# LightGCN scores kernel: regrouped rating transposes, split degree broadcast, and user-factor splitting moved to the Vector engine

A Trainium2 kernel in raw Bass, reviewed for correctness before it was run.

## The reference

~~~python
import numpy as np
import jax
import jax.numpy as jnp
def _softmax(x, axis=-1):
    return jax.nn.softmax(x, axis=axis)
def _gelu(x):
    return jax.nn.gelu(x, approximate=True)
def _silu(x):
    return jax.nn.silu(x)
def _sigmoid(x):
    return jax.nn.sigmoid(x)
def _layernorm(x, axis=-1, eps=1e-05):
    m = jnp.mean(x, axis=axis, keepdims=True)
    v = jnp.var(x, axis=axis, keepdims=True)
    return (x - m) / jnp.sqrt(v + eps)
def _scatter_add(tgt, idx, src, axis=0):
    return tgt.at[idx].add(src)
def _segment_sum(src, seg, n):
    return jax.ops.segment_sum(src, seg, n)
kernel_name = 'mk_rec_standalone_d1_rec_r8_f21417'
def setup_inputs(seed: int=0):
    np.random.seed(seed)
    _w = jnp.asarray
    def _rec_inputs():
        import jax
        import jax.numpy as jnp
        _rk = jax.random.key(seed)
        r_user_item_matrix = jax.random.uniform(jax.random.fold_in(_rk, 1), (2048, 750), jnp.float32, 0.0, 1)
        r_user_emb = -2.51807e-05 + 0.0199885 * jax.random.normal(jax.random.fold_in(_rk, 2), (2048, 64), jnp.float32)
        return (r_user_item_matrix, r_user_emb)
    r_user_item_matrix, r_user_emb = _rec_inputs()
    def _L0_rec_setup():
        import jax, jax.numpy as jnp
        import numpy as np
        U, I, F, H = (1000, 750, 128, 64)
        key = jax.random.key(seed)
        ks = jax.random.split(key, 7)
        return {'user_item_matrix': jax.random.uniform(ks[0], (U, I), dtype=jnp.float32), 'item_feature_matrix': jax.random.normal(ks[1], (I, F), dtype=jnp.float32), 'user_emb': jax.random.normal(ks[2], (U, H), dtype=jnp.float32) * 0.02, 'feat_w': jax.random.normal(ks[3], (F, H), dtype=jnp.float32) * (1.0 / np.sqrt(F)), 'feat_b': jax.random.normal(ks[4], (H,), dtype=jnp.float32) * 0.01, 'gcn_w': jax.random.normal(ks[5], (H, H), dtype=jnp.float32) * (1.0 / np.sqrt(H)), 'gcn_b': jax.random.normal(ks[6], (H,), dtype=jnp.float32) * 0.01}
    _L0_rec_all = _L0_rec_setup()
    _L0_rec_in = {k: v for k, v in _L0_rec_all.items() if k in ('item_feature_matrix', 'feat_w', 'feat_b', 'gcn_w', 'gcn_b')}
    del _L0_rec_all
    return {'r_user_item_matrix': r_user_item_matrix, 'r_user_emb': r_user_emb, 'L0_rec_item_feature_matrix': _L0_rec_in['item_feature_matrix'], 'L0_rec_feat_w': _L0_rec_in['feat_w'], 'L0_rec_feat_b': _L0_rec_in['feat_b'], 'L0_rec_gcn_w': _L0_rec_in['gcn_w'], 'L0_rec_gcn_b': _L0_rec_in['gcn_b']}
def reference(r_user_item_matrix, r_user_emb, L0_rec_item_feature_matrix, L0_rec_feat_w, L0_rec_feat_b, L0_rec_gcn_w, L0_rec_gcn_b):
    import jax
    import jax.numpy as jnp
    def _L0_rec_ref(user_item_matrix, item_feature_matrix, user_emb, feat_w, feat_b, gcn_w, gcn_b):
        import jax, jax.numpy as jnp
        import numpy as np
        U, I, F, H = (1000, 750, 128, 64)
        R = user_item_matrix
        d_u = jnp.clip(1.0 + R.sum(axis=1), 1e-08) ** (-0.5)
        d_i = jnp.clip(1.0 + R.sum(axis=0), 1e-08) ** (-0.5)
        item_feats = item_feature_matrix @ feat_w + feat_b
        fu = d_u[:, None] * user_emb
        fi = d_i[:, None] * item_feats
        support_u = d_u[:, None] * (fu + R @ fi)
        support_i = d_i[:, None] * (fi + R.T @ fu)
        user_out = support_u @ gcn_w + gcn_b
        item_out = support_i @ gcn_w + gcn_b
        return user_out @ item_out.T
    y = _L0_rec_ref(r_user_item_matrix, L0_rec_item_feature_matrix, r_user_emb, L0_rec_feat_w, L0_rec_feat_b, L0_rec_gcn_w, L0_rec_gcn_b)
    return y
_drawn_inputs = setup_inputs
def setup_inputs(seed=0):
    import zlib
    import numpy as np
    out = dict(_drawn_inputs(seed))
    spreads = {}
    factors = {}
    for name, (base, spread) in spreads.items():
        noise = np.random.default_rng([zlib.crc32(name.encode()), seed]).standard_normal(out[name].shape)
        drawn = base * np.exp(spread * noise) if base else spread * noise
        out[name] = jnp.asarray(drawn.astype(out[name].dtype))
    for name, factor in factors.items():
        out[name] = (out[name] * factor).astype(out[name].dtype)
    return out
~~~

## The kernel before

This version passed the check below.

~~~python
from contextlib import ExitStack
import concourse.bass as bass
from concourse import mybir
def lightgcn_scores(
    nc: bass.Bass,
    ratings: bass.AP,
    user_emb: bass.AP,
    user_emb_T: bass.AP,
    item_feat_T: bass.AP,
    small: bass.AP,
    scores: bass.AP,
):
    f32, f32r = mybir.dt.float32, mybir.dt.float32r
    ALU, ACT, AX = mybir.AluOpType, mybir.ActivationFunctionType, mybir.AxisListType
    P = 128
    USERS, ITEMS = ratings.shape
    H = user_emb.shape[1]
    TILES = USERS // P
    CHUNKS = 6
    IC = ITEMS // CHUNKS
    HALF = ITEMS // 2
    HPAD = HALF + 1
    UNITS = 4
    UW = USERS // UNITS // 2
    LOADS = [(0, 1), (1, 1)] + [(t, 2) for t in range(2, TILES, 2)]
    NL = len(LOADS)
    STORES = [(t, 1) for t in range(4)] + [(t, 2) for t in range(4, TILES - 2, 2)] + [(t, 1) for t in (TILES - 2, TILES - 1)]
    FLOOR = 1e-8
    R_dram = ratings.rearrange("(p t) i -> p t i", p=P)
    E_dram = user_emb.rearrange("(p t) h -> p t h", p=P)
    Y_dram = scores.rearrange("(p t) i -> p t i", p=P)
    def load_of(tile):
        return next(n for n, (t, k) in enumerate(LOADS) if t <= tile < t + k)
    with ExitStack() as ctx:
        def sb(name, shape, dt=f32):
            return ctx.enter_context(nc.sbuf_tensor(name, shape, dt))
        def sem(name):
            return ctx.enter_context(nc.semaphore(name))
        R = sb("R", [P, TILES, ITEMS])
        RT = sb("RT", [IC, CHUNKS, USERS])
        Y = sb("Y", [P, TILES, ITEMS])
        S = sb("S", [P, small.shape[1]])
        E = sb("E", [P, TILES, H])
        ET = sb("ET", [P, UNITS, UW])
        FT = sb("FT", [P, ITEMS])
        WD = sb("WD", [P, P])
        ident, WW, fwT = S[:, 0:P], S[:, P:2 * P], S[0:H, 2 * P:3 * P]
        gb, fb = S[:, 3 * P:3 * P + 1], S[0:H, 3 * P + 1:3 * P + 2]
        FW = sb("FW", [P, 2 * H])
        X = sb("X", [IC, CHUNKS, H])
        half_neg = sb("half_neg", [P, TILES])
        rsum = sb("rsum", [P, TILES])
        rdeg = sb("rdeg", [P, TILES])
        du = sb("du", [P, TILES])
        duE = sb("duE", [P, TILES, H])
        csum = sb("csum", [IC, CHUNKS, NL])
        cdeg = sb("cdeg", [IC, CHUNKS])
        cdeg1 = sb("cdeg1", [IC, CHUNKS])
        di = sb("di", [IC, CHUNKS])
        diX = sb("diX", [IC, CHUNKS, 2, H])
        DU = sb("DU", [P, UNITS, UW])
        DI = sb("DI", [P, 2, HALF])
        duT = sb("duT", [TILES, P])
        diT = sb("diT", [CHUNKS, IC])
        duET = sb("duET", [P, UNITS, UW])
        AG = sb("AG", [P, 2, HALF])
        us = sb("us", [P, 2, UW])
        vs = sb("vs", [P, 2, HALF])
        UO = sb("UO", [P, UNITS, 2, UW], f32r)
        Vh = sb("Vh", [P, 2, HPAD], f32r)
        Vl = sb("Vl", [P, 2, HPAD], f32r)
        PB = [ctx.enter_context(nc.psum_tensor(f"PB{i}", [P, 2, 512], f32)) for i in range(4)]
        s_load = [sem(f"s_load{n}") for n in range(NL)]
        s_small, s_feat, s_E, s_ET = (sem(f"s_{n}") for n in ("small", "feat", "E", "ET"))
        s_wd0, s_wd, s_exp, s_pads = sem("s_wd0"), sem("s_wd"), sem("s_exp"), sem("s_pads")
        s_fw_mm, s_fw, s_x_mm, s_x = (sem(f"s_{n}") for n in ("fw_mm", "fw", "x_mm", "x"))
        s_rsum, s_rdeg, s_du, s_duE = (sem(f"s_{n}") for n in ("rsum", "rdeg", "du", "duE"))
        s_T, s_RT = sem("s_T"), sem("s_RT")
        s_cdeg, s_di, s_diX = sem("s_cdeg"), sem("s_di"), sem("s_diX")
        s_duT_mm, s_duT, s_du_out, s_DU, s_duET = (sem(f"s_{n}") for n in ("duT_mm", "duT", "du_out", "DU", "duET"))
        s_diT_mm, s_diT, s_di_out, s_DI = (sem(f"s_{n}") for n in ("diT_mm", "diT", "di_out", "DI"))
        s_A, s_AG, s_V = sem("s_A"), sem("s_AG"), sem("s_V")
        s_B, s_us, s_uhi, s_ulo = (sem(f"s_{n}") for n in ("B", "us", "uhi", "ulo"))
        s_vs, s_vhi, s_vlo = (sem(f"s_{n}") for n in ("vs", "vhi", "vlo"))
        s_C, s_Y, s_stored = sem("s_C"), [sem("s_Y0"), sem("s_Y1")], sem("s_stored")
        di_dram = nc.dram_tensor("di_rows", (CHUNKS, IC), f32, kind="Internal").ap()
        du_dram = nc.dram_tensor("du_rows", (TILES, P), f32, kind="Internal").ap()
        block = ctx.enter_context(nc.Block())
        def by(t):
            return t % 2
        TURN = [1, 0] * (TILES // 2)
        def moved(t):
            return TURN[:t + 1].count(TURN[t])
        SCORES = [3, 0, 2] * 4 + [1, 3, 0, 2]
        BETWEEN = [(1, [4, 5]), None, (2, [0, 1, 2]), None, (2, [3, 4, 5]), None,
                   (3, [0, 1]), None, (3, [2, 3]), (3, [4, 5])]
        UNIT_AFTER = {t: q for t, (q, chunks) in enumerate(w or (0, [0]) for w in BETWEEN)
                      if chunks[-1] == CHUNKS - 1}
        @block.sync
        def _(sp):
            sp.dma_start(S[:, :], small).then_inc(s_small, 16)
            for n, (t, k) in enumerate(LOADS):
                sp.dma_start(R[:, t:t + k, :], R_dram[:, t:t + k, :]).then_inc(s_load[n], 16)
                if n == 1:
                    sp.dma_start(E[:, :, :], E_dram).then_inc(s_E, 16)
                    sp.dma_start(FT[:, :], item_feat_T).then_inc(s_feat, 16)
            sp.dma_start(ET[:, :, :], user_emb_T.rearrange("p (q n) -> p q n", q=UNITS)).then_inc(s_ET, 16)
            sp.wait_ge(s_duT, 1)
            sp.dma_start(du_dram, duT[:, :]).then_inc(s_du_out, 16)
            sp.wait_ge(s_du_out, 16)
            by_half = du_dram.rearrange("(q h j) p -> h q (j p)", q=UNITS, h=2)
            for h in range(2):
                sp.dma_start(DU[H * h:H * h + H, :, :],
                             by_half[h:h + 1].to_broadcast([H, UNITS, UW])).then_inc(s_DU, 16)
            for t, k in STORES:
                for e in range(2):
                    if TURN[:t + k].count(e):
                        sp.wait_ge(s_Y[e], TURN[:t + k].count(e))
                sp.dma_start(Y_dram[:, t:t + k, :], Y[:, t:t + k, :]).then_inc(s_stored, 16)
            sp.wait_ge(s_stored, 16 * len(STORES))
        def move_scores(eng, copy, t):
            eng.wait_ge(s_C, t + 1)
            copy(Y[:, t, :].rearrange("p (b i) -> p b i", b=2),
                 PB[SCORES[t]][:, :, 0:HALF]).then_inc(s_Y[TURN[t]], 1)
        @block.scalar
        def _(act):
            for g, (t, k) in enumerate(LOADS):
                for c in range(CHUNKS):
                    act.wait_ge(s_T, CHUNKS * g + c + 1)
                    nc.scalar.activation(RT[:, c, t * P:(t + k) * P], PB[1 + c // 2][0:IC, c % 2, 0:k * P],
                                         ACT.Identity, accum_out=csum[:, c, g:g + 1]).then_inc(s_RT, 1)
            def user_high(q):
                act.wait_ge(s_us, q + 1)
                for h in range(2):
                    rows = slice(H * h, H * h + H)
                    nc.scalar.activation(UO[rows, q, h, :], us[rows, q % 2, :], ACT.Identity,
                                         bias=gb[rows, :]).then_inc(s_uhi, 1)
            act.wait_ge(s_diT, 1)
            act.dma_start(di_dram, diT[:, :]).then_inc(s_di_out, 16)
            act.wait_ge(s_di_out, 16)
            act.dma_start(DI[:, :, :], di_dram.rearrange("(o b c) i -> o b (c i)", o=1, b=2)
                          .to_broadcast([P, 2, HALF])).then_inc(s_DI, 16)
            for b in range(2):
                act.wait_ge(s_vs, b + 1)
                nc.scalar.activation(Vh[:, b, 0:HALF], vs[:, b, :], ACT.Identity, bias=gb[:, :]).then_inc(s_vhi, 1)
            user_high(0)
            for t in range(TILES):
                if TURN[t] == 1:
                    move_scores(act, nc.scalar.copy, t)
                if t in UNIT_AFTER:
                    user_high(UNIT_AFTER[t])
        @block.gpsimd
        def _(pool):
            nc.gpsimd.memset(half_neg[:, :], -0.5).then_inc(s_exp, 1)
            nc.gpsimd.memset(WD[:, :], 0.0).then_inc(s_wd0, 1)
            pool.wait_ge(s_small, 16)
            pool.wait_ge(s_wd0, 1)
            for h in range(2):
                b = slice(H * h, H * h + H)
                nc.gpsimd.tensor_copy(WD[b, b], WW[b, b]).then_inc(s_wd, 1)
            pool.wait_ge(s_wd, 2)
            pool.wait_ge(s_exp, 1)
            pool.wait_ge(s_E, 16)
            for n, (t, k) in enumerate(LOADS):
                pool.wait_ge(s_rdeg, n + 1)
                if n >= 1:
                    pool.wait_ge(s_duE, n)
                nc.gpsimd.tensor_tensor(du[:, t:t + k], rdeg[:, t:t + k], half_neg[:, t:t + k],
                                        ALU.pow).then_inc(s_du, 1)
                pool.wait_ge(s_du, n + 1)
                nc.gpsimd.tensor_tensor(duE[:, t:t + k, :], E[:, t:t + k, :],
                                        du[:, t:t + k].unsqueeze(2).to_broadcast([P, k, H]),
                                        ALU.mult).then_inc(s_duE, 1)
            pool.wait_ge(s_duE, NL)
            pool.wait_ge(s_cdeg, 2)
            nc.gpsimd.tensor_tensor(di[:, :], cdeg1[:, :], half_neg[0:IC, 0:CHUNKS], ALU.pow).then_inc(s_di, 1)
            pool.wait_ge(s_di, 1)
            pool.wait_ge(s_ET, 16)
            pool.wait_ge(s_DU, 32)
            for q in range(UNITS):
                if q >= 1:
                    pool.wait_ge(s_duET, q)
                nc.gpsimd.tensor_tensor(duET[:, q, :], ET[:, q, :], DU[:, q, :], ALU.mult).then_inc(s_duET, 1)
        @block.vector
        def _(dve):
            nc.vector.memset(Vh[:, :, HALF:HPAD].bitcast(f32), 0.0).then_inc(s_pads, 1)
            nc.vector.memset(Vl[:, :, HALF:HPAD].bitcast(f32), 0.0).then_inc(s_pads, 1)
            def degrees(n):
                t, k = LOADS[n]
                dve.wait_ge(s_load[n], 16)
                nc.vector.reduce_sum(rsum[:, t:t + k], R[:, t:t + k, :], AX.X).then_inc(s_rsum, 1)
                dve.wait_ge(s_rsum, n + 1)
                nc.vector.tensor_scalar(rdeg[:, t:t + k], rsum[:, t:t + k], 1.0, FLOOR,
                                        ALU.add, ALU.max).then_inc(s_rdeg, 1)
            degrees(0)
            dve.wait_ge(s_fw_mm, 1)
            nc.vector.tensor_copy(FW[:, :], PB[0][:, 0, 0:2 * H]).then_inc(s_fw, 1)
            degrees(1)
            dve.wait_ge(s_fw, 1)
            dve.wait_ge(s_x_mm, 1)
            nc.vector.tensor_tensor(X[:, :, :], PB[3][0:IC, 1, 0:CHUNKS * H].rearrange("p (c h) -> p c h", c=CHUNKS),
                                    FW[0:IC, H:2 * H].unsqueeze(1).to_broadcast([IC, CHUNKS, H]),
                                    ALU.add).then_inc(s_x, 1)
            for n in range(2, NL):
                degrees(n)
            dve.wait_ge(s_duT_mm, 1)
            nc.vector.tensor_copy(duT[:, :], PB[1][0:TILES, 0, 0:P]).then_inc(s_duT, 1)
            dve.wait_ge(s_RT, NL * CHUNKS)
            nc.vector.reduce_sum(cdeg[:, :], csum[:, :, :], AX.X).then_inc(s_cdeg, 1)
            dve.wait_ge(s_cdeg, 1)
            nc.vector.tensor_scalar(cdeg1[:, :], cdeg[:, :], 1.0, FLOOR, ALU.add, ALU.max).then_inc(s_cdeg, 1)
            dve.wait_ge(s_di, 1)
            dve.wait_ge(s_x, 1)
            for a in range(2):
                nc.vector.tensor_tensor(diX[:, :, a, :], X[:, :, :],
                                        di[:, :].unsqueeze(2).to_broadcast([IC, CHUNKS, H]),
                                        ALU.mult).then_inc(s_diX, 1)
            dve.wait_ge(s_diT_mm, 1)
            nc.vector.tensor_copy(diT[:, :], PB[3][0:CHUNKS, 1, 0:IC]).then_inc(s_diT, 1)
            dve.wait_ge(s_A, 1)
            for b in range(2):
                nc.vector.tensor_copy(AG[:, b, :], PB[0][:, b, 0:HALF]).then_inc(s_AG, 1)
            def user_scaled(q):
                dve.wait_ge(s_B, q + 1)
                if q == 0:
                    dve.wait_ge(s_DU, 32)
                if q >= 2:
                    dve.wait_ge(s_uhi, 2 * q - 2)
                nc.vector.tensor_tensor(us[:, q % 2, :], PB[1][:, q % 2, UW * (q // 2):UW * (q // 2) + UW],
                                        DU[:, q, :], ALU.mult).then_inc(s_us, 1)
            def user_low(q):
                dve.wait_ge(s_us, q + 1)
                for h in range(2):
                    dve.wait_ge(s_uhi, 2 * q + h + 1)
                    rows, other = slice(H * h, H * h + H), slice(H - H * h, 2 * H - H * h)
                    nc.vector.scalar_tensor_tensor(out=UO[other, q, h, :], in0=us[rows, q % 2, :],
                                                   scalar=gb[rows, :], in1=UO[rows, q, h, :].bitcast(f32),
                                                   op0=ALU.add, op1=ALU.subtract).then_inc(s_ulo, 1)
            dve.wait_ge(s_small, 16)
            dve.wait_ge(s_DI, 16)
            for b in range(2):
                dve.wait_ge(s_V, b + 1)
                nc.vector.tensor_tensor(vs[:, b, :], PB[2][:, b, 0:HALF], DI[:, b, :], ALU.mult).then_inc(s_vs, 1)
            for b in range(2):
                dve.wait_ge(s_vhi, b + 1)
                nc.vector.scalar_tensor_tensor(out=Vl[:, b, 0:HALF], in0=vs[:, b, :], scalar=gb[:, :],
                                               in1=Vh[:, b, 0:HALF].bitcast(f32),
                                               op0=ALU.add, op1=ALU.subtract).then_inc(s_vlo, 1)
            user_scaled(0)
            user_low(0)
            for t in range(TILES):
                if TURN[t] == 0:
                    move_scores(dve, nc.vector.tensor_copy, t)
                if t in UNIT_AFTER:
                    user_scaled(UNIT_AFTER[t])
                    user_low(UNIT_AFTER[t])
        @block.tensor
        def _(pe):
            def transposes(g):
                t, k = LOADS[g]
                pe.wait_ge(s_load[g], 16)
                for c in range(CHUNKS):
                    if g >= 1:
                        pe.wait_ge(s_RT, CHUNKS * (g - 1) + c + 1)
                    for j in range(k):
                        last = nc.tensor.transpose(PB[1 + c // 2][0:IC, c % 2, j * P:(j + 1) * P],
                                                   R[:, t + j, c * IC:(c + 1) * IC], ident)
                    last.then_inc(s_T, 1)
            def aggregate(t):
                pe.wait_ge(s_duE, load_of(t + 1) + 1)
                for b in range(2):
                    for h in range(2):
                        last = nc.tensor.matmul(PB[0][H * h:H * h + H, b, 0:HALF], duE[:, t + h, :],
                                                R[:, t + h, b * HALF:(b + 1) * HALF],
                                                start=(t == 0), stop=(t == TILES - 2))
                if t == TILES - 2:
                    last.then_inc(s_A, 1)
            def propagate(q, chunks):
                out = PB[1][:, q % 2, UW * (q // 2):UW * (q // 2) + UW]
                for c in chunks:
                    for h in range(2):
                        u0 = (2 * q + h) * UW
                        nc.tensor.matmul(out[H * h:H * h + H, :], diX[:, c, 0, :], RT[:, c, u0:u0 + UW],
                                         start=(c == 0), stop=False, skip_group_check=True)
                if chunks[-1] == CHUNKS - 1:
                    pe.wait_ge(s_duET, q + 1)
                    nc.tensor.matmul(out, WD[:, :], duET[:, q, :], start=False, stop=True,
                                     skip_group_check=True).then_inc(s_B, 1)
            def score(t):
                q, h, j = t // 4, t // 2 % 2, t % 2
                pe.wait_ge(s_ulo, 2 * q + h + 1)
                if t >= 3 and SCORES[t] in SCORES[:t]:
                    before = t - 1 - SCORES[:t][::-1].index(SCORES[t])
                    pe.wait_ge(s_Y[TURN[before]], moved(before))
                elif t >= 3:
                    pe.wait_ge(s_us, UNITS)
                for b in range(2):
                    for V in (Vh, Vl):
                        if t == 0:
                            pe.wait_ge(s_vhi if V is Vh else s_vlo, b + 1)
                        last = nc.tensor.matmul(PB[SCORES[t]][:, b, 0:HPAD], UO[:, q, h, j * P:(j + 1) * P],
                                                V[:, b, :], start=(V is Vh), stop=(V is Vl))
                last.then_inc(s_C, 1)
            pe.wait_ge(s_small, 16)
            nc.tensor.matmul(PB[0][:, 0, 0:H], fwT, WW[0:H, 0:H], start=True, stop=True)
            nc.tensor.matmul(PB[0][:, 0, H:2 * H], fb.to_broadcast([H, P]), WW[0:H, 0:H], start=True,
                             stop=True).then_inc(s_fw_mm, 1)
            transposes(0)
            transposes(1)
            pe.wait_ge(s_feat, 16)
            pe.wait_ge(s_fw, 1)
            pe.wait_ge(s_RT, 2 * CHUNKS)
            for c in range(CHUNKS):
                last = nc.tensor.matmul(PB[3][0:IC, 1, c * H:(c + 1) * H], FT[:, c * IC:(c + 1) * IC], FW[:, 0:H],
                                        start=True, stop=True)
            last.then_inc(s_x_mm, 1)
            aggregate(0)
            pe.wait_ge(s_x, 1)
            transposes(2)
            transposes(3)
            aggregate(2)
            transposes(4)
            aggregate(4)
            transposes(5)
            transposes(6)
            aggregate(6)
            transposes(7)
            transposes(8)
            aggregate(8)
            pe.wait_ge(s_du, NL)
            pe.wait_ge(s_RT, CHUNKS * (NL - 1) + 1)
            nc.tensor.transpose(PB[1][0:TILES, 0, 0:P], du[:, :], ident).then_inc(s_duT_mm, 1)
            aggregate(10)
            pe.wait_ge(s_di, 1)
            nc.tensor.transpose(PB[3][0:CHUNKS, 1, 0:IC], di[:, :], ident[0:IC, 0:IC]).then_inc(s_diT_mm, 1)
            aggregate(12)
            aggregate(14)
            pe.wait_ge(s_diX, 2)
            for c in range(CHUNKS):
                at = IC * (c % 3)
                nc.tensor.matmul(PB[2][:, c // 3, at:at + IC], diX[:, c, :, :].rearrange("p a h -> p (a h)"),
                                 ident[0:IC, 0:IC], start=(c % 3 == 0), stop=False, is_transpose=True,
                                 skip_group_check=True)
            pe.wait_ge(s_duT, 1)
            pe.wait_ge(s_wd, 2)
            for b in range(2):
                pe.wait_ge(s_AG, b + 1)
                nc.tensor.matmul(PB[2][:, b, 0:HALF], WW[:, :], AG[:, b, :], start=False, stop=True,
                                 skip_group_check=True).then_inc(s_V, 1)
            propagate(0, list(range(CHUNKS)))
            propagate(1, list(range(4)))
            pe.wait_ge(s_diT, 1)
            pe.wait_ge(s_pads, 2)
            for t in range(TILES):
                score(t)
                if t < len(BETWEEN) and BETWEEN[t]:
                    q, chunks = BETWEEN[t]
                    if chunks[0] == 0 and q >= 2:
                        pe.wait_ge(s_us, q - 1)
                    propagate(q, chunks)
def kernel(r_user_item_matrix, r_user_emb, L0_rec_item_feature_matrix, L0_rec_feat_w, L0_rec_feat_b,
           L0_rec_gcn_w, L0_rec_gcn_b):
    import numpy as np
    import concourse.bacc as bacc
    from concourse.bass_utils import run_bass_kernel_spmd
    ratings, emb, feats, feat_w, feat_b, gcn_w, gcn_b = (
        np.asarray(a) for a in (r_user_item_matrix, r_user_emb, L0_rec_item_feature_matrix, L0_rec_feat_w,
                                L0_rec_feat_b, L0_rec_gcn_w, L0_rec_gcn_b))
    users, items = ratings.shape
    hidden = emb.shape[1]
    emb_T = emb.reshape(128, 4, 2, 2, hidden).transpose(2, 4, 1, 3, 0).reshape(2 * hidden, users // 2)
    small = np.zeros((128, 3 * 128 + 2), dtype=ratings.dtype)
    small[:, 0:128] = np.eye(128)
    small[:, 128:256] = np.tile(gcn_w, (2, 2))
    small[0:hidden, 256:384] = feat_w.T
    small[:, 384] = np.tile(gcn_b, 2)
    small[0:hidden, 385] = feat_b
    arrays = {"ratings": ratings, "user_emb": emb, "user_emb_T": emb_T, "item_feat_T": feats.T, "small": small}
    arrays = {name: np.ascontiguousarray(a) for name, a in arrays.items()}
    nc = bacc.Bacc("TRN2", target_bir_lowering=False, num_devices=1)
    args = [nc.dram_tensor(name, a.shape, mybir.dt.from_np(a.dtype), kind="ExternalInput").ap()
            for name, a in arrays.items()]
    out = nc.dram_tensor("scores", (users, items), mybir.dt.float32, kind="ExternalOutput").ap()
    lightgcn_scores(nc, *args, out)
    result = run_bass_kernel_spmd(nc, [arrays], core_ids=[0])
    return result.results[0]["scores"]
~~~

## The change

The change shortens the critical path between the last rating load and the first stored score tile. Transposes follow their own GROUPS list, with one four-tile group filling a PSUM bank. The broadcast of user degrees is split so that unit 0 can start while the item degrees go out first. The high and low float32r parts of the user factors are both produced on the Vector engine, and propagation of later units is gathered into fewer slots between score tiles, with the evacuation turns rebalanced to match.

~~~diff
--- before.py
+++ after.py
@@ -23,8 +23,10 @@
     UNITS = 4
     UW = USERS // UNITS // 2
     LOADS = [(0, 1), (1, 1)] + [(t, 2) for t in range(2, TILES, 2)]
     NL = len(LOADS)
+    GROUPS = [(0, 1), (1, 1), (2, 2), (4, 2), (6, 2), (8, 4), (12, 2), (14, 2)]
+    NG = len(GROUPS)
     STORES = [(t, 1) for t in range(4)] + [(t, 2) for t in range(4, TILES - 2, 2)] + [(t, 1) for t in (TILES - 2, TILES - 1)]
     FLOOR = 1e-8
     R_dram = ratings.rearrange("(p t) i -> p t i", p=P)
     E_dram = user_emb.rearrange("(p t) h -> p t h", p=P)
@@ -52,9 +54,9 @@
         rsum = sb("rsum", [P, TILES])
         rdeg = sb("rdeg", [P, TILES])
         du = sb("du", [P, TILES])
         duE = sb("duE", [P, TILES, H])
-        csum = sb("csum", [IC, CHUNKS, NL])
+        csum = sb("csum", [IC, CHUNKS, NG])
         cdeg = sb("cdeg", [IC, CHUNKS])
         cdeg1 = sb("cdeg1", [IC, CHUNKS])
         di = sb("di", [IC, CHUNKS])
         diX = sb("diX", [IC, CHUNKS, 2, H])
@@ -76,9 +78,10 @@
         s_fw_mm, s_fw, s_x_mm, s_x = (sem(f"s_{n}") for n in ("fw_mm", "fw", "x_mm", "x"))
         s_rsum, s_rdeg, s_du, s_duE = (sem(f"s_{n}") for n in ("rsum", "rdeg", "du", "duE"))
         s_T, s_RT = sem("s_T"), sem("s_RT")
         s_cdeg, s_di, s_diX = sem("s_cdeg"), sem("s_di"), sem("s_diX")
-        s_duT_mm, s_duT, s_du_out, s_DU, s_duET = (sem(f"s_{n}") for n in ("duT_mm", "duT", "du_out", "DU", "duET"))
+        s_duT_mm, s_duT, s_du_out, s_DU0, s_duET = (sem(f"s_{n}") for n in ("duT_mm", "duT", "du_out", "DU0", "duET"))
+        s_DU = sem("s_DU")
         s_diT_mm, s_diT, s_di_out, s_DI = (sem(f"s_{n}") for n in ("diT_mm", "diT", "di_out", "DI"))
         s_A, s_AG, s_V = sem("s_A"), sem("s_AG"), sem("s_V")
         s_B, s_us, s_uhi, s_ulo = (sem(f"s_{n}") for n in ("B", "us", "uhi", "ulo"))
         s_vs, s_vhi, s_vlo = (sem(f"s_{n}") for n in ("vs", "vhi", "vlo"))
@@ -87,16 +90,14 @@
         du_dram = nc.dram_tensor("du_rows", (TILES, P), f32, kind="Internal").ap()
         block = ctx.enter_context(nc.Block())
         def by(t):
             return t % 2
-        TURN = [1, 0] * (TILES // 2)
+        TURN = [1, 0] * 5 + [1, 1] + [0, 1] * 2
         def moved(t):
             return TURN[:t + 1].count(TURN[t])
         SCORES = [3, 0, 2] * 4 + [1, 3, 0, 2]
-        BETWEEN = [(1, [4, 5]), None, (2, [0, 1, 2]), None, (2, [3, 4, 5]), None,
-                   (3, [0, 1]), None, (3, [2, 3]), (3, [4, 5])]
-        UNIT_AFTER = {t: q for t, (q, chunks) in enumerate(w or (0, [0]) for w in BETWEEN)
-                      if chunks[-1] == CHUNKS - 1}
+        BETWEEN = {3: [(1, [4, 5]), (2, [0, 1, 2, 3])], 7: [(2, [4, 5]), (3, [0, 1, 2, 3])], 9: [(3, [4, 5])]}
+        UNIT_AFTER = {t: q for t, work in BETWEEN.items() for q, chunks in work if chunks[-1] == CHUNKS - 1}
         @block.sync
         def _(sp):
             sp.dma_start(S[:, :], small).then_inc(s_small, 16)
             for n, (t, k) in enumerate(LOADS):
@@ -109,10 +110,14 @@
             sp.dma_start(du_dram, duT[:, :]).then_inc(s_du_out, 16)
             sp.wait_ge(s_du_out, 16)
             by_half = du_dram.rearrange("(q h j) p -> h q (j p)", q=UNITS, h=2)
             for h in range(2):
-                sp.dma_start(DU[H * h:H * h + H, :, :],
-                             by_half[h:h + 1].to_broadcast([H, UNITS, UW])).then_inc(s_DU, 16)
+                sp.dma_start(DU[H * h:H * h + H, 0:1, :],
+                             by_half[h:h + 1, 0:1].to_broadcast([H, 1, UW])).then_inc(s_DU0, 16)
+            sp.wait_ge(s_di_out, 16)
+            for h in range(2):
+                sp.dma_start(DU[H * h:H * h + H, 1:UNITS, :],
+                             by_half[h:h + 1, 1:UNITS].to_broadcast([H, UNITS - 1, UW])).then_inc(s_DU, 16)
             for t, k in STORES:
                 for e in range(2):
                     if TURN[:t + k].count(e):
                         sp.wait_ge(s_Y[e], TURN[:t + k].count(e))
@@ -123,33 +128,24 @@
             copy(Y[:, t, :].rearrange("p (b i) -> p b i", b=2),
                  PB[SCORES[t]][:, :, 0:HALF]).then_inc(s_Y[TURN[t]], 1)
         @block.scalar
         def _(act):
-            for g, (t, k) in enumerate(LOADS):
+            for g, (t, k) in enumerate(GROUPS):
                 for c in range(CHUNKS):
                     act.wait_ge(s_T, CHUNKS * g + c + 1)
                     nc.scalar.activation(RT[:, c, t * P:(t + k) * P], PB[1 + c // 2][0:IC, c % 2, 0:k * P],
                                          ACT.Identity, accum_out=csum[:, c, g:g + 1]).then_inc(s_RT, 1)
-            def user_high(q):
-                act.wait_ge(s_us, q + 1)
-                for h in range(2):
-                    rows = slice(H * h, H * h + H)
-                    nc.scalar.activation(UO[rows, q, h, :], us[rows, q % 2, :], ACT.Identity,
-                                         bias=gb[rows, :]).then_inc(s_uhi, 1)
             act.wait_ge(s_diT, 1)
             act.dma_start(di_dram, diT[:, :]).then_inc(s_di_out, 16)
             act.wait_ge(s_di_out, 16)
             act.dma_start(DI[:, :, :], di_dram.rearrange("(o b c) i -> o b (c i)", o=1, b=2)
                           .to_broadcast([P, 2, HALF])).then_inc(s_DI, 16)
             for b in range(2):
                 act.wait_ge(s_vs, b + 1)
                 nc.scalar.activation(Vh[:, b, 0:HALF], vs[:, b, :], ACT.Identity, bias=gb[:, :]).then_inc(s_vhi, 1)
-            user_high(0)
             for t in range(TILES):
                 if TURN[t] == 1:
                     move_scores(act, nc.scalar.copy, t)
-                if t in UNIT_AFTER:
-                    user_high(UNIT_AFTER[t])
         @block.gpsimd
         def _(pool):
             nc.gpsimd.memset(half_neg[:, :], -0.5).then_inc(s_exp, 1)
             nc.gpsimd.memset(WD[:, :], 0.0).then_inc(s_wd0, 1)
@@ -175,10 +171,12 @@
             pool.wait_ge(s_cdeg, 2)
             nc.gpsimd.tensor_tensor(di[:, :], cdeg1[:, :], half_neg[0:IC, 0:CHUNKS], ALU.pow).then_inc(s_di, 1)
             pool.wait_ge(s_di, 1)
             pool.wait_ge(s_ET, 16)
-            pool.wait_ge(s_DU, 32)
+            pool.wait_ge(s_DU0, 32)
             for q in range(UNITS):
+                if q == 1:
+                    pool.wait_ge(s_DU, 32)
                 if q >= 1:
                     pool.wait_ge(s_duET, q)
                 nc.gpsimd.tensor_tensor(duET[:, q, :], ET[:, q, :], DU[:, q, :], ALU.mult).then_inc(s_duET, 1)
         @block.vector
@@ -204,9 +202,9 @@
             for n in range(2, NL):
                 degrees(n)
             dve.wait_ge(s_duT_mm, 1)
             nc.vector.tensor_copy(duT[:, :], PB[1][0:TILES, 0, 0:P]).then_inc(s_duT, 1)
-            dve.wait_ge(s_RT, NL * CHUNKS)
+            dve.wait_ge(s_RT, NG * CHUNKS)
             nc.vector.reduce_sum(cdeg[:, :], csum[:, :, :], AX.X).then_inc(s_cdeg, 1)
             dve.wait_ge(s_cdeg, 1)
             nc.vector.tensor_scalar(cdeg1[:, :], cdeg[:, :], 1.0, FLOOR, ALU.add, ALU.max).then_inc(s_cdeg, 1)
             dve.wait_ge(s_di, 1)
@@ -222,44 +220,49 @@
                 nc.vector.tensor_copy(AG[:, b, :], PB[0][:, b, 0:HALF]).then_inc(s_AG, 1)
             def user_scaled(q):
                 dve.wait_ge(s_B, q + 1)
                 if q == 0:
+                    dve.wait_ge(s_DU0, 32)
+                if q == 1:
                     dve.wait_ge(s_DU, 32)
-                if q >= 2:
-                    dve.wait_ge(s_uhi, 2 * q - 2)
                 nc.vector.tensor_tensor(us[:, q % 2, :], PB[1][:, q % 2, UW * (q // 2):UW * (q // 2) + UW],
                                         DU[:, q, :], ALU.mult).then_inc(s_us, 1)
-            def user_low(q):
+            def user_parts(q):
                 dve.wait_ge(s_us, q + 1)
+                nc.vector.tensor_scalar(UO[:, q, :, :], us[:, q % 2, :].unsqueeze(1).to_broadcast([P, 2, UW]),
+                                        gb[:, :], None, ALU.add).then_inc(s_uhi, 1)
+                dve.wait_ge(s_uhi, q + 1)
                 for h in range(2):
-                    dve.wait_ge(s_uhi, 2 * q + h + 1)
                     rows, other = slice(H * h, H * h + H), slice(H - H * h, 2 * H - H * h)
                     nc.vector.scalar_tensor_tensor(out=UO[other, q, h, :], in0=us[rows, q % 2, :],
                                                    scalar=gb[rows, :], in1=UO[rows, q, h, :].bitcast(f32),
                                                    op0=ALU.add, op1=ALU.subtract).then_inc(s_ulo, 1)
+            def item_low(b):
+                dve.wait_ge(s_vhi, b + 1)
+                nc.vector.scalar_tensor_tensor(out=Vl[:, b, 0:HALF], in0=vs[:, b, :], scalar=gb[:, :],
+                                               in1=Vh[:, b, 0:HALF].bitcast(f32),
+                                               op0=ALU.add, op1=ALU.subtract).then_inc(s_vlo, 1)
             dve.wait_ge(s_small, 16)
             dve.wait_ge(s_DI, 16)
             for b in range(2):
                 dve.wait_ge(s_V, b + 1)
                 nc.vector.tensor_tensor(vs[:, b, :], PB[2][:, b, 0:HALF], DI[:, b, :], ALU.mult).then_inc(s_vs, 1)
-            for b in range(2):
-                dve.wait_ge(s_vhi, b + 1)
-                nc.vector.scalar_tensor_tensor(out=Vl[:, b, 0:HALF], in0=vs[:, b, :], scalar=gb[:, :],
-                                               in1=Vh[:, b, 0:HALF].bitcast(f32),
-                                               op0=ALU.add, op1=ALU.subtract).then_inc(s_vlo, 1)
+            item_low(0)
             user_scaled(0)
-            user_low(0)
+            user_parts(0)
+            item_low(1)
             for t in range(TILES):
                 if TURN[t] == 0:
                     move_scores(dve, nc.vector.tensor_copy, t)
                 if t in UNIT_AFTER:
                     user_scaled(UNIT_AFTER[t])
-                    user_low(UNIT_AFTER[t])
+                    user_parts(UNIT_AFTER[t])
         @block.tensor
         def _(pe):
             def transposes(g):
-                t, k = LOADS[g]
-                pe.wait_ge(s_load[g], 16)
+                t, k = GROUPS[g]
+                for n in range(load_of(t), load_of(t + k - 1) + 1):
+                    pe.wait_ge(s_load[n], 16)
                 for c in range(CHUNKS):
                     if g >= 1:
                         pe.wait_ge(s_RT, CHUNKS * (g - 1) + c + 1)
                     for j in range(k):
@@ -321,15 +324,14 @@
             aggregate(2)
             transposes(4)
             aggregate(4)
             transposes(5)
+            aggregate(6)
             transposes(6)
-            aggregate(6)
             transposes(7)
-            transposes(8)
             aggregate(8)
             pe.wait_ge(s_du, NL)
-            pe.wait_ge(s_RT, CHUNKS * (NL - 1) + 1)
+            pe.wait_ge(s_RT, CHUNKS * (NG - 1) + 1)
             nc.tensor.transpose(PB[1][0:TILES, 0, 0:P], du[:, :], ident).then_inc(s_duT_mm, 1)
             aggregate(10)
             pe.wait_ge(s_di, 1)
             nc.tensor.transpose(PB[3][0:CHUNKS, 1, 0:IC], di[:, :], ident[0:IC, 0:IC]).then_inc(s_diT_mm, 1)
@@ -352,10 +354,9 @@
             pe.wait_ge(s_diT, 1)
             pe.wait_ge(s_pads, 2)
             for t in range(TILES):
                 score(t)
-                if t < len(BETWEEN) and BETWEEN[t]:
-                    q, chunks = BETWEEN[t]
+                for q, chunks in BETWEEN.get(t, []):
                     if chunks[0] == 0 and q >= 2:
                         pe.wait_ge(s_us, q - 1)
                     propagate(q, chunks)
 def kernel(r_user_item_matrix, r_user_emb, L0_rec_item_feature_matrix, L0_rec_feat_w, L0_rec_feat_b,
~~~

## The check

The check is the build for the chip, then a run in the instruction-level simulator with its race detector on. The run must end, and the outputs must be finite and agree with the reference within bounds. The ways it can end:

A. it passes
B. a data race: two accesses to the same memory (SBUF, PSUM or DRAM) that nothing orders, a PSUM bank conflict among them
C. a semaphore race: a wait that different increments can meet, or an increment or clear that is not ordered with a wait and can change what the wait sees
D. deadlock or hang: instructions wait on each other for ever, whether the build finds the cycle, the simulator stops, or the run times out
E. NaN or inf turns up in an output or on the way
F. wrong values: finite, but they differ from the reference by more than the check allows
G. a read of memory that was never written or still holds another tile's data, or an access out of bounds
H. the build refuses the kernel: no space, an operand or instruction that the hardware rules do not allow, or a check of the builder such as low-precision accumulation
I. the chip stops the program with an error

## The review, before the run

**Transpose groups.** The `GROUPS` entry (8, 4) writes 4·128 = 512 fp32 columns, exactly one bank.
- `transposes(5)` waits for `s_load[5]` and `s_load[6]` through `load_of(8)` and `load_of(11)`. These also cover `aggregate(8)` and `aggregate(10)`.
- PE calls groups 0..7 once each, so `s_T` and `s_RT` both reach 48. DVE waits on `NG * CHUNKS` = 48.
- `csum` has NG = 8 columns, and all are written.
- The du transpose into PB[1] bank 0 waits for `s_RT` ≥ 43, which is the last group's chunk 0. `propagate(0)` reuses that bank after `s_duT`.
- The X matmul's wait of 12 still means groups 0 and 1.

**Split DU.** Two DMAs of 16 each bring `s_DU0` to 32, and two more bring `s_DU` to 32. Every wait asks for the full total.
- Slices `0:1` and `1:UNITS` are disjoint. Pool and DVE wait on `s_DU` at q == 1, before any read of units 1 to 3.
- SP's new `sp.wait_ge(s_di_out, 16)` depends on diT, `s_di`, `s_cdeg` and the RT evacuations. None of these needs DU, so there is no cycle.
- The source shapes [1,1,256] and [1,3,256] broadcast to the destination shapes.

**User parts.** `tensor_scalar(UO[:, q, :, :], ...)` now writes all 128 partitions for both h. The low parts then overwrite the `other` rows.
- `dve.wait_ge(s_uhi, q + 1)` orders both that overwrite and the read of the high rows. `s_uhi` now counts one per unit, and no old `2*q` wait remains.
- For h = 0 the low write goes to rows 64..127 of slot 0. For h = 1 it goes to rows 0..63 of slot 1. Neither touches high rows still needed.
- PE's `s_ulo` wait of 2q+h+1 covers the high write transitively.
- The dropped `s_uhi` wait before reusing `us[:, q % 2, :]` protected ScalarE reads, which are gone. The remaining readers are earlier DVE instructions. `user_parts(q-1)` also waits on an `s_us` increment issued after them.
- SBUF inputs and the pointer scalar share a start partition in each `scalar_tensor_tensor`.

**Score banks and turns.** TURN has 10+2+4 = 16 entries. ACT takes 0, 2, 4, 6, 8, 10, 11, 13, 15, and DVE takes 1, 3, 5, 7, 9, 12, 14.
- Reuse waits: score 10 (PB[0], after 7) needs `s_Y[0]` ≥ 4; score 13 (PB[3], after 9) needs `s_Y[0]` ≥ 5; score 14 (after 10) needs `s_Y[1]` ≥ 6; score 15 (after 11) needs `s_Y[1]` ≥ 7. All match the engines' order.
- Store waits come from the same TURN list.

**Propagation.** Unit 2 enters PB[1] bank 0 after `s_us` ≥ 1. Unit 3 enters bank 1 after `s_us` ≥ 2. Score 12 takes both banks after `s_us` ≥ 4.
- While PE starts unit 2 in bank 0, DVE reads unit 1 in bank 1; the next pair swaps the banks. There is no collision, and a start flag clears only bits of finished units.

**Deadlock.** Score 4 needs `s_ulo` 3. DVE gives it after `move_scores(3)` and `s_B` 2, which PE raises straight after score 3.
- Scores 8 and 12 follow the same pattern after tiles 7 and 9.
- Score 0 needs `s_vlo` 2, now behind `user_parts(0)`. That needs only `s_B` 1 and `s_DU0`, both already on their way.

**Space and numerics.** SBUF comes to roughly 202 KB per partition, below the 208 KiB limit. The float32r high part is the same sum, written by DVE instead of ACT; DVE already wrote float32r low parts.

**Least trust:** the new `tensor_scalar` with `None` as second scalar, no second operation, a step-0 input and a float32r output. Its form is new here, though its shapes agree and its scalar is a [128,1] fp32 column.

Chances: A 90%, B 3%, C 1%, D 1%, E 0.5%, F 1.5%, G 0.5%, H 2%, I 0.5%.
Forecast: A.

## The result

The version passed the check.

## An earlier try

An earlier version of this change deadlocked:

~~~text
DeadlockException: Deadlock detected!
simulate(): machine quiescent with 16 timeline(s) still parked — deadlock:
  core 0 I-205: parked on SemWait { wait: SyncWait { sync_type: semaphore, id: 147, ant_name: Some("s_vs"), wait_mode: sem_ge_imm, wait_value: Some(1), wait_reg: None }, receive_overhead_ns: 8 }
  core 0 I-207: parked on DeviceAcquire { device: Engine { engine: Activation, component: WAIT_STAGE }, role: OTHER, parts: DeviceParts { mask: 65535, mode: 0 } }
  core 0 I-209: parked on DeviceAcquire { device: Engine { engine: Activation, component: WAIT_STAGE }, role: OTHER, parts: DeviceParts { mask: 65535, mode: 0 } }
  core 0 I-211: parked on DeviceAcquire { device: Engine { engine: Activation, component: WAIT_STAGE }, role: OTHER, parts: DeviceParts { mask: 65535, mode: 0 } }
  core 0 I-213: parked on DeviceAcquire { device: Engine { engine: Activation, component: WAIT_STAGE }, role: OTHER, parts: DeviceParts { mask: 65535, mode: 0 } }
  core 0 I-215: parked on DeviceAcquire { device: Engine { engine: Activation, component: WAIT_STAGE }, role: OTHER, parts: DeviceParts { mask: 65535, mode: 0 } }
[cut]
~~~

From that version to this one:

~~~diff
--- before.py
+++ after.py
@@ -134,6 +134,11 @@
                     act.wait_ge(s_T, CHUNKS * g + c + 1)
                     nc.scalar.activation(RT[:, c, t * P:(t + k) * P], PB[1 + c // 2][0:IC, c % 2, 0:k * P],
                                          ACT.Identity, accum_out=csum[:, c, g:g + 1]).then_inc(s_RT, 1)
+            act.wait_ge(s_diT, 1)
+            act.dma_start(di_dram, diT[:, :]).then_inc(s_di_out, 16)
+            act.wait_ge(s_di_out, 16)
+            act.dma_start(DI[:, :, :], di_dram.rearrange("(o b c) i -> o b (c i)", o=1, b=2)
+                          .to_broadcast([P, 2, HALF])).then_inc(s_DI, 16)
             for b in range(2):
                 act.wait_ge(s_vs, b + 1)
                 nc.scalar.activation(Vh[:, b, 0:HALF], vs[:, b, :], ACT.Identity, bias=gb[:, :]).then_inc(s_vhi, 1)
~~~

## Why

The run that passed covers the whole version. One paired run isolates a single block, and it decides one point.

**The item-degree chain.** The earlier try lacked five ACT lines that write `di_dram`, wait on `s_di_out` and load `DI`.
- Waiter: ACT, past its evacuation loop, at `act.wait_ge(s_vs, b + 1)`. The tool shows this as a `sem_ge_imm` on `s_vs` with value 1.
- Holder: DVE. Its multiply into `vs` increments `s_vs`, but in code order it stands after `dve.wait_ge(s_DI, 16)`. Without those lines nothing increments `s_DI`.
- So ACT waits for DVE, and DVE waits for an increment that no instruction makes. The cause is a missing producer, not two engines holding each other.
- By the code, SP would also stay at its new `sp.wait_ge(s_di_out, 16)`, Pool at `s_DU` for unit 1, and PE at the first `s_ulo` wait. The printed lines show only ACT, and the rest is cut.

Restoring the lines gave a pass. Their place also matters: ACT issues both DMAs before it waits on `s_vs`. Below that wait, ACT would wait for `vs`, which needs `DI`, which ACT had not yet loaded (not run).

**Counts after regrouping.** `GROUPS` has 8 entries and `LOADS` has 9, so `s_RT` ends at 48. DVE waits for `NG * CHUNKS` = 48, and PE waits for `CHUNKS * (NG - 1) + 1` = 43, the last use of the first bank of `PB[1]`. With `NL` left in place the values would be 54 and 49, which `s_RT` never reaches (not run). A `csum` still `NL` wide would have a ninth column that no instruction writes, and `reduce_sum` would read it (not run).

**The four-tile group.** It writes 512 fp32 columns, one full bank. `for n in range(load_of(t), load_of(t + k - 1) + 1)` makes PE wait for both loads behind it. Waiting on `s_load[g]` alone would cover only tiles 8 and 9, leaving nothing between the load of tiles 10 and 11 and their transposes (not run).

**Both halves of UO on DVE.** The new `tensor_scalar` writes all 128 partitions of both `h` slots. The low parts then overwrite the `other` rows. `dve.wait_ge(s_uhi, q + 1)` orders that overwrite and the read of the high rows, with one increment per unit. The `other` rows of slot `h` first hold the wrong users, and only the overwrite makes them right. PE waits for `s_ulo` at `2 * q + h + 1`, so it reads a slot only afterwards.

**Reuse of us.** Unit q writes `us[:, q % 2, :]`, last read by unit q-2. Those readers are now DVE instructions. `user_parts(q-1)` waits on an `s_us` increment made by an instruction issued after them on the same in-order engine.

**PSUM banks.** Unit 2 starts in bank 0 of `PB[1]` after `s_us` ≥ 1, while DVE reads unit 1 in bank 1. Unit 3 swaps the banks after `s_us` ≥ 2. Score tile 12 takes both banks after `pe.wait_ge(s_us, UNITS)`. Score tiles 3 to 11 and 13 to 15 wait through `moved(before)`, computed from the same `TURN` list that assigns the movers.

**Progress.** `BETWEEN` finishes units 1, 2 and 3 after tiles 3, 7 and 9. They are first needed at tiles 4, 8 and 12. DVE reaches each of these three through `UNIT_AFTER`, built from the same table. Finishing unit 1 after tile 4 would leave score 4 waiting for a unit that PE had not yet propagated (not run).

**Not settled.** Only one omission was run. No run removes the other waits singly, so none is shown to be necessary. No timing is shown, so the gain is unknown.

## On a chip

The pass leaves open how a chip rounds the float32r high part now that DVE writes it; nothing shown speaks to that. The race detector looked for PSUM bank conflicts in the simulated run; on a chip, a real overlap of two engines on one PSUM bank and quadrant is what the Trainium skill's page "PSUM — Partial Sum Buffer" says raises an error and spoils data; by the code, semaphore waits keep PE and DVE from using one bank of `PB[1]` at the same time in the changed propagation.

## The review in hindsight

The forecast was right. It rested on recounting semaphores that the change touched, among them 48 against `NG * CHUNKS`, 43 for the du transpose, one `s_uhi` per unit, and 32 each for `s_DU0` and `s_DU`. It also checked that each unit is finished before the score tile that needs it.

There is one real gap. The review says that SP's `s_di_out` wait depends on "diT, `s_di`, `s_cdeg` and the RT evacuations" and that "None of these needs DU". It does not name the ACT instructions that increment `s_di_out` and `s_DI`, nor check that they precede ACT's wait on `s_vs`. The earlier try failed exactly there. Searching for `.then_inc(s_di_out, 16)` and `.then_inc(s_DI, 16)` and reading their places in the ACT block answers that before any run.

The place it trusted least, the `tensor_scalar` with `None`, built and ran without trouble.

## What to carry to other kernels

When code is moved or deleted around a semaphore, name for every remaining wait the instruction that increments it, and check where that instruction stands in its own engine's order. An engine's wait may look starved by another engine when the missing producer belonged in its own block, as with `s_vs`, `s_DI` and the ACT DMAs here. Where one loop list is split into two of different length, recompute each wait total from the list that now drives its increments.
